# A change to a kernel

A Trainium2 kernel in raw Bass. Each change is traced through the code before it is run; then its result is given, and at the end why.

## The inputs

From the reference program:

~~~python
kernel_name = 'mk_conv_seq_d1_conv_nchw256_a8ae09'
_drawn_inputs = setup_inputs
def setup_inputs(seed: int = 0):
    np.random.seed(seed)
    _w = jnp.asarray
    def _rec_inputs():
        import jax
        import jax.numpy as jnp
        _gk = jax.random.key(seed)
        x = -0.000125 + 0.9999 * jax.random.normal(jax.random.fold_in(_gk, 1), (8, 256, 128, 128), jnp.float32)
        return x
    x = _rec_inputs()
    def _L0_conv_setup():
        import jax, jax.numpy as jnp
        import numpy as np
        M = 7
        EPS = 1e-08
        def _aniso_kernels(params):
            theta = jnp.arctan2(params[:, 0], params[:, 1]) / 2.0 + jnp.pi / 2.0
            lam1 = jnp.exp(params[:, 2])
            lam2 = 1.0 / (lam1 + EPS)
            lin = jnp.linspace(-(M // 2), M // 2, M, dtype=params.dtype)
            yy, xx = jnp.meshgrid(lin, lin, indexing='ij')
            cos_t = jnp.cos(theta)[:, None, None]
            sin_t = jnp.sin(theta)[:, None, None]
            x_rot = xx * cos_t + yy * sin_t
            y_rot = -xx * sin_t + yy * cos_t
            k = jnp.exp(-(x_rot ** 2 / (2.0 * lam1[:, None, None] ** 2) + y_rot ** 2 / (2.0 * lam2[:, None, None] ** 2)))
            return k / (k.sum(axis=(1, 2), keepdims=True) + EPS)
        key = jax.random.key(seed)
        ks = jax.random.split(key, 6)
        B, C, H, W = (8, 256, 128, 128)
        return {'x': jax.random.normal(ks[0], (B, C, H, W), dtype=jnp.float32), 'w1': jax.random.normal(ks[1], (M * M, 32), dtype=jnp.float32) * 0.1, 'b1': jnp.zeros((32,), dtype=jnp.float32), 'w2': jax.random.normal(ks[2], (32, 3), dtype=jnp.float32) * 0.1, 'b2': jnp.zeros((3,), dtype=jnp.float32), 'wr': jax.random.normal(ks[3], (256, 256), dtype=jnp.float32) * (1.0 / 16.0)}
    _L0_conv_all = _L0_conv_setup()
    _L0_conv_in = {k: v for k, v in _L0_conv_all.items() if k in ('w1', 'b1', 'w2', 'b2', 'wr', )}
    del _L0_conv_all
    return {
        "x": x,
        "L0_conv_w1": _L0_conv_in["w1"],
        "L0_conv_b1": _L0_conv_in["b1"],
        "L0_conv_w2": _L0_conv_in["w2"],
        "L0_conv_b2": _L0_conv_in["b2"],
        "L0_conv_wr": _L0_conv_in["wr"],
    }
def setup_inputs(seed=0):
    import zlib
    import numpy as np
    out = dict(_drawn_inputs(seed))
    spreads = {'L0_conv_b1': (0.0, 0.324), 'L0_conv_b2': (0.0, 0.1)}
    factors = {'L0_conv_w1': 4.141}
    for name, (base, spread) in spreads.items():
        noise = np.random.default_rng([zlib.crc32(name.encode()), seed]).standard_normal(out[name].shape)
        drawn = base * np.exp(spread * noise) if base else spread * noise
        out[name] = jnp.asarray(drawn.astype(out[name].dtype))
    for name, factor in factors.items():
        out[name] = (out[name] * factor).astype(out[name].dtype)
    return out
~~~

## The kernel

This version passes the check below. Parts that the changes do not touch are left out, as marked.

~~~python
from contextlib import ExitStack
import numpy as np
import concourse.bass as bass
from concourse import mybir
F32 = mybir.dt.float32
ALU = mybir.AluOpType
ACT = mybir.ActivationFunctionType
AX = mybir.AxisListType
P = 128
NB, C, H, W = 8, 256, 128, 128
KS = 7
R = 3
EPS = 1e-8
TH = 2.0 * np.pi / 128
CH = C // P
NR = 7
FG = C // 32
ROWS = 4
TILES = H // ROWS
UNITS = TILES // 2
TOTAL = NB * TILES
SLOTS = 4 * UNITS
XS = 4
ZS = 4
RS = 16
CN = 32
OG = 16
GI = C // OG
CENTRE_PAIRS = 25
GLAG = 3
EARLY = 4
FRONT_PLACE = [[0, 1, 2, 3, 4, 5, 0, 1], [4, 5, 0, 1, 4, 5, 0, 1]]
def front_place(b, g):
    return FRONT_PLACE[b][g] if b < 2 else g % 2
def front_loads(b, g):
    return 1 + sum(front_place(bb, gg) == front_place(b, g) for bb in range(b + 1) for gg in range(FG)
                   if (bb, gg) < (b, g))
def place_before(b, g):
    k = b * FG + g
    for i in range(k - 1, -1, -1):
        if front_place(*divmod(i, FG)) == front_place(b, g):
            return divmod(i, FG)
TERMS = [(0, 1, 0, 1, 1), (0, -1, 1, 1, 2), (0, 1, 0, 2, 3), (0, -1, 1, 2, 4), (0, 1, 0, 3, 5), (0, -1, 1, 3, 6),
         (1, 1, 0, 1, 0), (1, 2, 0, 2, 1), (1, -2, 1, 2, 2), (1, 2, 0, 3, 3), (1, -2, 1, 3, 4),
         (2, -1, 1, 1, 0), (2, -2, 0, 2, 2), (2, -2, 1, 2, 1), (2, -2, 0, 3, 4), (2, -2, 1, 3, 3),
         (3, 1, 0, 2, 0), (3, 2, 0, 3, 1), (3, -2, 1, 3, 2),
         (4, -1, 1, 2, 0), (4, -2, 0, 3, 2), (4, -2, 1, 3, 1),
         (5, 1, 0, 3, 0), (6, -1, 1, 3, 0)]
SCALES = [-1, 1, -2, 2]
def term_rounds():
    rounds, left = [], list(TERMS)
    while left:
        seen, now = set(), []
        for t in list(left):
            if t[0] not in seen:
                seen.add(t[0])
                now.append(t)
                left.remove(t)
        rounds.append(now)
    return rounds
ROUNDS = term_rounds()
AT_SPEC, AT_FREQ, AT_HID, AT_PAR, AT_EPS, AT_EPST, AT_TAB, AT_WKN, AT_KN, AT_KAP = 0, 1, 6, 9, 15, 16, 18, 20, 22, 24
AT_BT = {2: 0, 4: 1, 7: 2, 10: 3}
AT_BM = {3: 0, 5: 1, 8: 2, 11: 3}
AT_INIT = {36: 0, 37: 1, 38: 2, 39: 3}
AT_RAW = {12 + 7 * g: g for g in range(FG)}
AT_TURN = {14 + 7 * g: g for g in range(FG)}
AT_LOAD = {7 * g + 2 * i: (g, i) for g in range(FG) for i in range(4)}
AT_ROUND = {19 + i // 2: range(i, i + 2) for i in range(0, len(TERMS), 2)}
FLAT = [t for now in ROUNDS for t in now]
AT_PAD = {41: 0, 42: 1, 46: 2, 50: 3}
AT_GT = {43: 0, 44: 1, 48: 2, 52: 3}
FIRST_RAW = {5: 0, 8: 1, 11: 2, 13: 3, 15: 4, 17: 5, 19: 6, 22: 7}
FIRST_TURN = {10: 0, 12: 1, 14: 2, 16: 3, 18: 4, 20: 5, 23: 6, 25: 7}
FIRST_MIX = {30: 0, 32: 1, 55: 2, 59: 3}
def a_order():
    items = []
    for p in range(-1, NB - 1):
        q, f = p + 1, p + 2
        for s in range(SLOTS):
            for at, name in ((AT_SPEC, "spec"), (AT_FREQ, "freq"), (AT_HID, "hid"), (AT_PAR, "par"), (AT_EPS, "eps"),
                             (AT_EPST, "epst"), (AT_TAB, "tab"), (AT_WKN, "wkn"), (AT_KN, "kn"), (AT_KAP, "kap")):
                if s == at:
                    items.append((name, q, 0))
            for at, name in ((AT_BT, "bt"), (AT_BM, "bm"), (AT_INIT, "init"), (AT_GT, "gt")):
                if s in at:
                    items.append((name, q, at[s]))
            for at, name in ((AT_RAW, "raw"), (AT_TURN, "turn")):
                if s in at and 2 <= f < NB:
                    items.append((name, f, at[s]))
    return {item: i for i, item in enumerate(items)}
def waves(sign):
    n = np.arange(P)
    s = np.where(n % 2 == 1, float(sign), 1.0)
    cols = [s]
    for q in range(1, R + 1):
        cols += [s * np.cos(TH * q * n), s * np.sin(TH * q * n)]
    return np.stack(cols, 1)
def wrapped():
    v = np.zeros((KS, NR, NR), complex)
    def wave(q, s):
        u = np.zeros(NR, complex)
        if q == 0:
            u[0] = 1
        else:
            u[2 * abs(q) - 1] = 1
            u[2 * abs(q)] = s * 1j * np.sign(q)
        return u
    for j in range(-R, R + 1):
        for q in range(-R, R + 1):
            src = q + j
# ... lines 112 to 114 left out
CORNER_PAIRS = [(a, b) for a in range(R + 1, KS) for b in range(KS)]
GAMMA_ORDER = np.arange(C).reshape(4, 4, 4, 4).transpose(0, 2, 1, 3).reshape(C)
def tables():
# ... lines 118 to 128 left out
    v = wrapped()
    corner = np.zeros((49, len(CORNER_PAIRS), 49))
    for i, (a, b) in enumerate(CORNER_PAIRS):
        for aa, bb in ((a, b), (KS - 1 - a, KS - 1 - b)) if b != R else ():
            t = np.einsum("rp,sq->pqrs", v[aa], v[bb]).real
            corner[:, i, :] += t.reshape(49, 49)
    fold = np.zeros((32 + KS, NR, P))
    for row, s, part, j, p in TERMS:
        fold[32 * part + j + R, row, :] += -s / P * nyq[:, p]
    spread_m = np.zeros((NR, NR, NR, P))
# ... lines 139 to 173 left out
def build(nc, xn_d, xc_d, xm_d, w1a, w1b, b1, w2, b2, wrt, wrg, tab, out):
    with ExitStack() as ctx:
        def sb(name, shape, dt=F32):
            return ctx.enter_context(nc.sbuf_tensor(name, shape, dt))
        def sem(name):
            return ctx.enter_context(nc.semaphore(name))
        res = sb("res", [P, RS, ROWS, C])
        zs = sb("zs", [P, ZS, ROWS, C])
        xc = sb("xc", [P, XS, CH, ROWS * P])
        xn = sb("xn", [P, 2, 4, 8, P])
        turned = sb("turned", [P, GI, P])
        gd = sb("gd", [P, NR, C])
# ... lines 186 to 196 left out
        grid = sb("grid_sb", [P, 2, 63])
        corner = sb("corner_sb", [49, len(CORNER_PAIRS), 49])
        ident = sb("ident_sb", [P, P])
        fold = sb("fold_sb", [32 + KS, NR, P])
# ... lines 201 to 211 left out
        pc = sb("pc", [P, 40])
        kn = sb("kn", [P, len(SCALES), 6])
        cen = sb("cen", [CENTRE_PAIRS, 1])
        hid = sb("hid", [32, 1])
# ... lines 216 to 225 left out
        padded = bmix[:, :].rearrange("p (o r) -> p o r", r=8)
        corner_terms = gd[0:49, :, :].rearrange("p r o -> p (r o)")[:, 0:len(CORNER_PAIRS) * 49]\
            .rearrange("p (i f) -> p i f", f=49)
        places = [xn[:, 0, :, :, :], xn[:, 1, :, :, :]]
        places += [res[:, 4 * k:4 * k + 4, :, :].rearrange("p t n o -> p t (n o)").rearrange("p t (c m) -> p t c m", m=P)
                   for k in range(4)]
        ps = ctx.enter_context(nc.psum_tensor("ps", [P, 8, 512], F32))
        A = 7
        D = 6
# ... lines 235 to 239 left out
        xc_in = [sem(f"xc_in{i}") for i in range(XS)]
        xm_in = [sem(f"xm_in{i}") for i in range(RS)]
        stored = [sem(f"stored{i}") for i in range(RS)]
        a_mm, a_read = sem("a_mm"), sem("a_read")
        z_mm, z_sb = sem("z_mm"), sem("z_sb")
# ... lines 245 to 252 left out
        expo_set, exp_set, kern_set = sem("expo_set"), sem("exp_set"), sem("kern_set")
        tab_set, cmap_set = sem("tab_set"), sem("cmap_set")
        gamma_done, pad_set = sem("gamma_done"), sem("pad_set")
        dve_step = sem("dve_step")
# ... lines 257 to 261 left out
        CONST_READY = 16 * len(consts)
        MEMSETS = 4
        at_a = a_order()
        def front_used(engine, b, g):
            if b < 2:
                engine.wait_ge(pre_mm, b * FG + g + 1)
            else:
                engine.wait_ge(a_mm, at_a["raw", b, g] + 1)
        def gam_before(u):
            return min(4 * (u + GLAG), GI * 4 * NB)
        block_ctx = ctx.enter_context(nc.Block())
        @block_ctx.sync
        def _(sp):
            def load_piece(b, g, i):
                if i == 0 and place_before(b, g):
                    front_used(sp, *place_before(b, g))
                at, c = front_place(b, g), 32 * g + 8 * i
                sp.dma_start(places[at][:, i, :, :], xn_d[b, :, c:c + 8, :]).then_inc(xn_in[at], 16)
            def load_front(b, g):
                for i in range(4):
                    load_piece(b, g, i)
            def load_mix(t):
                if t >= XS:
                    sp.wait_ge(z_mm, 2 * (t - XS) + 2)
                sp.dma_start(xc[:, t % XS, :, :], xc_d[t // TILES, t % TILES]).then_inc(xc_in[t % XS], 16)
            def load_res(t):
                if t >= RS:
                    sp.wait_ge(stored[t % RS], 16 * (t // RS))
                elif t % 4 == 0:
                    front_used(sp, *[divmod(k, FG) for k in range(2 * FG)
                                     if front_place(*divmod(k, FG)) == 2 + t // 4][-1])
                n = ROWS * (t % TILES)
                sp.dma_start(res[:, t % RS, :, :], xm_d[t // TILES, :, n:n + ROWS, :]).then_inc(xm_in[t % RS], 16)
            for dst, src in first_consts:
                sp.dma_start(dst[:], src).then_inc(first_in, 16)
            for g in range(FG):
                load_front(0, g)
                if g == 5:
                    for dst, src in consts:
                        sp.dma_start(dst[:], src).then_inc(const_in, 16)
            for g in range(6):
                load_front(1, g)
            for t in range(XS):
                load_mix(t)
            for g in range(6, FG):
                load_front(1, g)
            for t in range(RS):
                load_res(t)
            for t in range(TOTAL):
                p, s = t // TILES, 2 * (t % TILES)
                if t + XS < TOTAL:
                    load_mix(t + XS)
                if RS <= t + 13 < TOTAL:
                    load_res(t + 13)
                if p + 2 < NB:
                    for at in (s, s + 1):
                        if at in AT_LOAD:
                            load_piece(p + 2, *AT_LOAD[at])
        @block_ctx.gpsimd
        def _(pool):
            for t in range(TOTAL):
                pool.wait_ge(y_set, 4 * (t + 1))
                pool.wait_ge(gam_add, GI * (t // 8 + 1))
                v = res[:, t % RS, :, :]
                nc.gpsimd.tensor_tensor(v, v, zs[:, t % ZS, :, :], ALU.add).then_inc(r_add, 1)
                pool.wait_ge(r_add, t + 1)
                n = ROWS * (t % TILES)
                pool.dma_start(out[t // TILES, :, n:n + ROWS, :], v).then_inc(stored[t % RS], 16)
            for s in range(RS):
                pool.wait_ge(stored[s], 16 * (TOTAL // RS))
        @block_ctx.tensor
        def _(pe):
            mm = nc.tensor.matmul
            tr = nc.tensor.transpose
            def bank_free(name, b, i=0):
                n = at_a[name, b, i]
                if n:
                    pe.wait_ge(a_read, n)
            def front_project(b, g):
                pe.wait_ge(xn_in[front_place(b, g)], 64 * front_loads(b, g))
                bank_free("raw", b, g)
                for a in range(2):
                    for j in range(4):
                        last = mm(ps[32 * j:32 * j + 32, A, :], proj[:, a, :], xn[:, g % 2, :, 2 * j + a, :],
                                  start=(a == 0), stop=(a == 1))
                last.then_inc(a_mm, 1)
            def first_project(b, g):
                k = b * FG + g
                pe.wait_ge(xn_in[front_place(b, g)], 64 * front_loads(b, g))
                if k >= 2:
                    pe.wait_ge(pre_sb, k - 1)
                for a in range(2):
                    for j in range(4):
                        last = mm(ps[32 * j:32 * j + 32, k % 2, :], proj[:, a, :],
                                  places[front_place(b, g)][:, :, 2 * j + a, :], start=(a == 0), stop=(a == 1))
                last.then_inc(pre_mm, 1)
            def first_turn(b, g):
                k = b * FG + g
                pe.wait_ge(pre_sb, k + 1)
                if k >= 2:
                    pe.wait_ge(pre_beta, k - 1)
                for i in range(4):
                    last = tr(ps[:, 2 + k % 2, P * i:P * (i + 1)], dsb[:, k % 2, P * i:P * (i + 1)], ident[:])
                last.then_inc(pre_turn, 1)
            def front_turn(b, g):
                bank_free("turn", b, g)
                for i in range(4):
                    last = tr(ps[:, A, P * i:P * (i + 1)], raw[:, P * i:P * (i + 1)], ident[:])
                last.then_inc(a_mm, 1)
            def mix(t, pair):
                if pair == 0:
                    pe.wait_ge(xc_in[t % XS], 16 * (t // XS + 1))
                if t >= 1:
                    pe.wait_ge(z_sb, 2 * t - 1 + pair)
                else:
                    pe.wait_ge(pre_sb, 2 * FG)
                for i in range(2):
                    n = 2 * pair + i
                    for h in range(CH):
                        last = mm(ps[:, pair, C * i:C * (i + 1)], xc[:, t % XS, h, P * n:P * (n + 1)],
                                  wrt_sb[:, h, :], start=(h == 0), stop=(h == CH - 1))
                last.then_inc(z_mm, 1)
            def clear_delta():
                zeros = kn8[:, 0, 0:64, :].rearrange("p n s -> p (n s)")
                mm(ps[:, D, :], zeros[:, 0:P], zeros, start=True, stop=True)
            def project(u):
                b, first = divmod(8 * u, H)
                pe.wait_ge(z_sb, 4 * u + 4)
                if u >= 1:
                    pe.wait_ge(d_sb, u)
                for e in range(2):
                    for j in range(4):
                        last = mm(ps[32 * j:32 * j + 8, D, C * e:C * (e + 1)], kn8[:, b % 2, first + 4 * e + j, :],
                                  zs[:, (2 * u + e) % ZS, j, :], start=True, stop=True)
                last.then_inc(d_mm, 1)
            def spread(u):
                pe.wait_ge(d_sb, u + 1)
                pe.wait_ge(gam_add, gam_before(u + 1))
                if u >= 1:
                    pe.wait_ge(y_set, 8 * u)
                for e in range(2):
                    for j in range(4):
                        last = mm(ps[:, 2 + j, C * e:C * (e + 1)], expand[32 * j:32 * j + 8, :],
                                  dsb[32 * j:32 * j + 8, u % 2, C * e:C * (e + 1)], start=True, stop=True)
                last.then_inc(q_mm, 1)
            def gamma_spread(u):
                chunk, v = divmod(u + GLAG, 4)
                if chunk >= NB * 4:
                    return
                b, ci = divmod(chunk, 4)
                if u >= 1:
                    pe.wait_ge(y_set, 8 * u)
                if u == -GLAG:
                    pe.wait_ge(pre_beta, 2 * FG)
                pe.wait_ge(a_read, at_a["gt", b, v] + 1)
                if gam_before(u) > 0:
                    pe.wait_ge(gam_add, gam_before(u))
                for i in range(4):
                    for j in range(4):
                        rows = slice(32 * j, 32 * j + 32)
                        tile = ps[:, 2 + j, :].rearrange("p (n o) -> p n o", o=OG)
                        last = mm(tile[:, :, 4 * i:4 * i + 4], turned[rows, 4 * v + i, :], comb[rows, ci, :],
                                  start=True, stop=True)
                last.then_inc(gam_mm, 1)
            def slot(p, s):
                q, f = p + 1, p + 2
                if q < NB:
                    chain(q, s)
                if f == 1:
                    if s in FIRST_RAW:
                        first_project(f, FIRST_RAW[s])
                    if s in FIRST_TURN:
                        first_turn(f, FIRST_TURN[s])
                    if s in FIRST_MIX:
                        mix(FIRST_MIX[s], 0)
                        mix(FIRST_MIX[s], 1)
                elif f < NB:
                    if s in AT_RAW:
                        front_project(f, AT_RAW[s])
                    if s in AT_TURN:
                        front_turn(f, AT_TURN[s])
            def chain(q, s):
                if s == AT_SPEC:
                    bank_free("spec", q)
                    for j in range(4):
                        last = mm(ps[32 * j:32 * j + 32, A, :], waves_m[:, 0, :],
                                  beta[:, 2 * j:2 * j + 2, :].rearrange("p r o -> p (r o)"), start=True, stop=True)
                    last.then_inc(a_mm, 1)
                if s == AT_FREQ:
                    bank_free("freq", q)
                    for r in range(2):
                        last = mm(ps[0:32 + CENTRE_PAIRS, A, 0:C], freq[:, r, :], raw[:, C * r:C * (r + 1)],
                                  start=(r == 0), stop=(r == 1))
                    last.then_inc(a_mm, 1)
                if s in AT_BT:
                    i = AT_BT[s]
                    bank_free("bt", q, i)
                    for r in range(2 * i, min(2 * i + 2, NR)):
# ... lines 460 to 462 left out
                    last.then_inc(a_mm, 1)
                if s in AT_BM:
                    i = AT_BM[s]
                    bank_free("bm", q, i)
                    for r in range(2 * i, min(2 * i + 2, NR)):
# ... lines 468 to 471 left out
                    last.then_inc(a_mm, 1)
                if s == AT_HID:
                    bank_free("hid", q)
                    pe.wait_ge(cen_set, q + 1)
                    mm(ps[0:32, A, 0:1], w1a_sb[:], cen[:], start=True, stop=False)
                    mm(ps[0:32, A, 0:1], w1b_sb[:], cen[0:CENTRE_PAIRS - 1, :],
                       start=False, stop=True).then_inc(a_mm, 1)
                if s == AT_PAR:
                    bank_free("par", q)
                    pe.wait_ge(hid_set, q + 1)
                    mm(ps[:, A, 0:3], hid_rep[:], w2_sb[:], start=True, stop=False)
                    mm(ps[:, A, 0:3], ones[0:1, :], b2_sb[:], start=False, stop=True).then_inc(a_mm, 1)
                if s == AT_EPS:
                    bank_free("eps", q)
                    for j in range(4):
                        last = mm(ps[32 * j:32 * j + 32, A, :], waves_m[:, 1, :], bmix[:, 512 * j:512 * j + 512],
                                  start=True, stop=True)
                    last.then_inc(a_mm, 1)
                if s == AT_EPST:
                    bank_free("epst", q)
                    for r in range(2):
                        last = mm(ps[0:49, A, 0:C], gather[:, r, :], raw[:, C * r:C * (r + 1)],
                                  start=(r == 0), stop=(r == 1))
                    last.then_inc(a_mm, 1)
                if s == AT_TAB:
                    bank_free("tab", q)
                    pe.wait_ge(kern_set, q + 1)
# ... lines 499 to 503 left out
                    last.then_inc(a_mm, 1)
                if s == AT_WKN:
                    bank_free("wkn", q)
                    pe.wait_ge(tab_set, q + 1)
# ... lines 508 to 511 left out
                    last.then_inc(a_mm, 1)
                if s == AT_KN:
                    bank_free("kn", q)
                    for r in range(3, NR):
                        last = mm(ps[:, A, H * (r - 3):H * (r - 2)], fold[:, r, :], ks2[:], start=True, stop=True)
                    last.then_inc(a_mm, 1)
                if s == AT_KAP:
                    bank_free("kap", q)
                    pe.wait_ge(cmap_set, q + 1)
                    mm(ps[0:49, A, 0:C], cmap[:], eps_t[:], start=True, stop=True).then_inc(a_mm, 1)
                if s in AT_INIT:
                    i = AT_INIT[s]
                    bank_free("init", q, i)
                    for r in range(2 * i, min(2 * i + 2, NR)):
                        last = mm(ps[:, A, C * (r % 2):C * (r % 2 + 1)], spread_m[:, r, :], kap[:], start=True, stop=True)
                    last.then_inc(a_mm, 1)
                if s in AT_GT:
                    v = AT_GT[s]
                    bank_free("gt", q, v)
                    pe.wait_ge(pad_set, 4 * q + v + 1)
                    for i in range(4):
                        idx = 4 * v + i
                        src = padded[:, OG * idx:OG * (idx + 1), :].rearrange("p o r -> p (o r)")
                        last = tr(ps[:, A, P * i:P * (i + 1)], src, ident[:])
                    last.then_inc(a_mm, 1)
            pe.wait_ge(first_in, 16 * len(first_consts))
            for g in range(FG):
                first_project(0, g)
                if g >= 1:
                    first_turn(0, g - 1)
            first_turn(0, FG - 1)
            pe.wait_ge(pre_beta, FG)
            pe.wait_ge(const_in, CONST_READY)
            pe.wait_ge(const_set, MEMSETS)
            clear_delta()
            for u in range(-UNITS, NB * UNITS):
                p, s = u // UNITS, 4 * (u % UNITS)
                if 2 * u >= EARLY:
                    mix(2 * u, 0)
                slot(p, s)
                if 2 * u >= EARLY:
                    mix(2 * u, 1)
                if u >= 1:
                    spread(u - 1)
                slot(p, s + 1)
                if 2 * u >= EARLY:
                    mix(2 * u + 1, 0)
                slot(p, s + 2)
                if 2 * u >= EARLY:
                    mix(2 * u + 1, 1)
                if u >= -GLAG:
                    gamma_spread(u)
                slot(p, s + 3)
                if u >= 0:
                    project(u)
            spread(NB * UNITS - 1)
        @block_ctx.scalar
        def _(act):
            def copy(o, i):
                return nc.scalar.activation(o, i, ACT.Copy)
            def bank_full(name, b, i=0):
                act.wait_ge(a_mm, at_a[name, b, i] + 1)
            def front_raw(b, g):
                bank_full("raw", b, g)
                copy(raw[:], ps[:, A, :]).then_inc(a_read, 1)
            def front_turned(b, g):
                bank_full("turn", b, g)
                copy(beta[:, :, 32 * g:32 * (g + 1)],
                     ps[:, A, :].rearrange("p (c r) -> p r c", r=16)[:, 0:2 * NR, :]).then_inc(a_read, 1)
            def first_raw(b, g):
                k = b * FG + g
                act.wait_ge(pre_mm, k + 1)
                if k >= 2:
                    act.wait_ge(pre_turn, k - 1)
                copy(dsb[:, k % 2, :], ps[:, k % 2, :]).then_inc(pre_sb, 1)
            def first_turned(b, g):
                k = b * FG + g
                act.wait_ge(pre_turn, k + 1)
                copy(beta[:, :, 32 * g:32 * (g + 1)],
                     ps[:, 2 + k % 2, :].rearrange("p (c r) -> p r c", r=16)[:, 0:2 * NR, :]).then_inc(pre_beta, 1)
            def z_rows(t, pair):
                act.wait_ge(z_mm, 2 * t + pair + 1)
                if t >= ZS:
                    act.wait_ge(r_add, t - ZS + 1)
                copy(zs[:, t % ZS, 2 * pair:2 * pair + 2, :], ps[:, pair, :].rearrange("p (n o) -> p n o", n=2))\
                    .then_inc(z_sb, 1)
            def delta_rows(u):
                act.wait_ge(d_mm, u + 1)
                if u >= 2:
                    act.wait_ge(q_mm, u - 1)
                copy(dsb[:, u % 2, :], ps[:, D, :]).then_inc(d_sb, 1)
            def chain(q, s):
                if s in AT_BT:
                    i = AT_BT[s]
                    width = 512 if i < 3 else 256
                    bank_full("bt", q, i)
                    copy(raw[:, 0:width], ps[:, A, 0:width]).then_inc(a_read, 1)
                if s in AT_BM:
                    i = AT_BM[s]
                    width = 512 if i < 3 else 256
                    bank_full("bm", q, i)
                    copy(bmix[:, 512 * i:512 * i + width], ps[:, A, 0:width]).then_inc(a_read, 1)
                if s == AT_SPEC:
                    bank_full("spec", q)
                    copy(raw[:], ps[:, A, :]).then_inc(a_read, 1)
                if s == AT_FREQ:
                    bank_full("freq", q)
                    nc.scalar.activation(power[:], ps[0:32 + CENTRE_PAIRS, A, 0:C], ACT.Square).then_inc(a_read, 1)
                if s == AT_FREQ + 2:
                    act.wait_ge(power_set, q + 1)
                    nc.scalar.activation(power[0:CENTRE_PAIRS, :], power[0:CENTRE_PAIRS, :], ACT.Sqrt,
                                         scale=(1.0 / (P * C)) ** 2).then_inc(mag_set, 1)
                if s == AT_PAR + 1:
                    act.wait_ge(rsq_set, q + 1)
                    nc.scalar.activation(pc[:, 14:15], pc[:, 13:14], ACT.Sqrt).then_inc(rad_set, 1)
                if s == AT_PAR + 3:
                    act.wait_ge(hsq_set, q + 1)
                    nc.scalar.activation(pc[:, 20:21], pc[:, 19:20], ACT.Sqrt).then_inc(half_set, 1)
                    nc.scalar.activation(pc[:, 27:28], pc[:, 2:3], ACT.Exp).then_inc(lam_set, 1)
                if s == AT_PAR + 6:
                    act.wait_ge(expo_set, q + 1)
                    nc.scalar.activation(g4[:], g3[:], ACT.Exp, scale=-1.0).then_inc(exp_set, 1)
                if s == AT_EPS:
                    bank_full("eps", q)
                    copy(raw[:], ps[:, A, :]).then_inc(a_read, 1)
                if s == AT_EPST:
                    bank_full("epst", q)
                    copy(eps_t[:], ps[0:49, A, 0:C]).then_inc(a_read, 1)
                if s == AT_WKN:
                    bank_full("wkn", q)
                    copy(wt[:, q % 2, :], ps[:, A, 0:H])
                    copy(kn8[:, q % 2, :, 0:3].rearrange("p n r -> p r n"),
                         ps[:, A, H:4 * H].rearrange("p (r n) -> p r n", r=3)).then_inc(a_read, 1)
                if s == AT_KN:
                    bank_full("kn", q)
                    copy(kn8[:, q % 2, :, 3:7].rearrange("p n r -> p r n"),
                         ps[:, A, :].rearrange("p (r n) -> p r n", r=4)).then_inc(a_read, 1)
                if s == AT_KAP:
                    bank_full("kap", q)
                    copy(kap[:], ps[0:49, A, 0:C]).then_inc(a_read, 1)
                if s in AT_PAD:
                    v = AT_PAD[s]
                    act.wait_ge(gamma_done, q + 1)
                    copy(padded[:, 64 * v:64 * v + 64, 0:NR].rearrange("p o r -> p r o"),
                         gd[:, :, 64 * v:64 * v + 64]).then_inc(pad_set, 1)
                if s in AT_GT:
                    v = AT_GT[s]
                    bank_full("gt", q, v)
                    copy(turned[:, 4 * v:4 * v + 4, :], ps[:, A, :].rearrange("p (i m) -> p i m", m=P))\
                        .then_inc(a_read, 1)
            def slot(p, s):
                q, f = p + 1, p + 2
                if q < NB:
                    chain(q, s)
                if f == 1:
                    if s in FIRST_RAW:
                        first_raw(f, FIRST_RAW[s])
                    if s in FIRST_TURN:
                        first_turned(f, FIRST_TURN[s])
                    if s in FIRST_MIX:
                        z_rows(FIRST_MIX[s], 0)
                        z_rows(FIRST_MIX[s], 1)
                elif f < NB:
                    if s in AT_RAW:
                        front_raw(f, AT_RAW[s])
                    if s in AT_TURN:
                        front_turned(f, AT_TURN[s])
            for g in range(FG):
                first_raw(0, g)
                if g >= 1:
                    first_turned(0, g - 1)
            first_turned(0, FG - 1)
            for u in range(-UNITS, NB * UNITS):
                p, s = u // UNITS, 4 * (u % UNITS)
                if u >= 1:
                    delta_rows(u - 1)
                for i in range(4):
                    if 2 * u >= EARLY:
                        z_rows(2 * u + i // 2, i % 2)
                    slot(p, s + i)
            delta_rows(NB * UNITS - 1)
        @block_ctx.vector
        def _(dve):
# ... lines 695 to 697 left out
            def mark(ins):
                step[0] += 1
                ins.then_inc(dve_step, 1)
            def settle():
                dve.wait_ge(dve_step, step[0])
            def link(ins):
                mark(ins)
                settle()
# ... lines 706 to 708 left out
            nc.vector.memset(ks2[:], 0.0).then_inc(const_set, 1)
            dve.wait_ge(const_in, CONST_READY)
            dve.wait_ge(const_set, MEMSETS)
            def col(i, j=None):
                return pc[:, i:(i + 1 if j is None else j)]
            def bank_full(name, b, i=0):
                dve.wait_ge(a_mm, at_a[name, b, i] + 1)
            def total_power(k):
                dve.wait_ge(a_read, at_a["freq", k, 0] + 1)
                real, imag = power[0:CENTRE_PAIRS, :], power[32:32 + CENTRE_PAIRS, :]
                tt(real, real, imag, ALU.add).then_inc(power_set, 1)
            def centre(k):
                dve.wait_ge(mag_set, k + 1)
                nc.vector.tensor_reduce(cen[:], power[0:CENTRE_PAIRS, :], AX.X, ALU.add).then_inc(cen_set, 1)
            def hidden(k):
                bank_full("hid", k)
                ts(hid[:], ps[0:32, A, 0:1], b1_sb[:], 0.0, ALU.add, ALU.max).then_inc(a_read, 1)
                dve.wait_ge(a_read, at_a["hid", k, 0] + 1)
                ts(hid_rep[:], ones[:], hid[:], None, ALU.mult).then_inc(hid_set, 1)
            def direction(k):
                bank_full("par", k)
                cp(col(0, 3), ps[:, A, 0:3]).then_inc(a_read, 1)
                dve.wait_ge(a_read, at_a["par", k, 0] + 1)
                link(stt(col(3, 5), col(0, 2), -1.0, col(0, 2), ALU.mult, ALU.max))
                link(tt(col(5), col(3), col(4), ALU.max))
                link(ts(col(6), col(5), 0.0, None, ALU.is_equal))
                link(tt(col(7), col(5), col(6), ALU.add))
                link(nc.vector.reciprocal(col(8), col(7)))
                link(ts(col(9, 11), col(0, 2), col(8), None, ALU.mult))
                link(tt(col(10), col(10), col(6), ALU.add))
                link(tt(col(11, 13), col(9, 11), col(9, 11), ALU.mult))
                tt(col(13), col(11), col(12), ALU.add).then_inc(rsq_set, 1)
            def half_angle(k):
                dve.wait_ge(rad_set, k + 1)
                link(nc.vector.reciprocal(col(15), col(14)))
                link(ts(col(16, 18), col(9, 11), col(15), None, ALU.mult))
                link(stt(col(18), col(17), -1.0, col(17), ALU.mult, ALU.max))
                ts(col(19), col(18), 0.5, 0.5, ALU.mult, ALU.add).then_inc(hsq_set, 1)
            def exponents(k):
                dve.wait_ge(half_set, k + 1)
                dve.wait_ge(lam_set, k + 1)
                link(nc.vector.reciprocal(col(21), col(20)))
                link(stt(col(22), col(16), 0.5, col(21), ALU.mult, ALU.mult))
                mark(ts(col(23), col(17), 0.0, None, ALU.is_ge))
                mark(tt(col(24), col(20), col(22), ALU.subtract))
                mark(tt(col(28), col(27), col(27), ALU.mult))
                mark(ts(col(30), col(27), EPS, None, ALU.add))
                settle()
                mark(stt(col(25), col(24), col(23), col(22), ALU.mult, ALU.add))
                mark(stt(col(26), col(24), col(23), col(20), ALU.mult, ALU.subtract))
                mark(ts(col(28), col(28), 2.0, None, ALU.mult))
                mark(nc.vector.reciprocal(col(31), col(30)))
                settle()
                mark(nc.vector.reciprocal(col(29), col(28)))
                mark(tt(col(32), col(31), col(31), ALU.mult))
                mark(ts(g1[:], grid[:, 1, :], col(25), None, ALU.mult))
                mark(ts(g2[:], grid[:, 0, :], col(25), None, ALU.mult))
                settle()
                mark(ts(col(32), col(32), 2.0, None, ALU.mult))
                mark(stt(g3[:], grid[:, 0, :], col(26), g1[:], ALU.mult, ALU.add))
                mark(stt(g4[:], grid[:, 1, :], col(26), g2[:], ALU.mult, ALU.subtract))
                settle()
                mark(nc.vector.reciprocal(col(33), col(32)))
                mark(tt(g1[:], g3[:], g3[:], ALU.mult))
                mark(tt(g2[:], g4[:], g4[:], ALU.mult))
                settle()
                link(ts(g2[:], g2[:], col(33), None, ALU.mult))
                stt(g3[:], g1[:], col(29), g2[:], ALU.mult, ALU.add).then_inc(expo_set, 1)
            def normalise(k):
                dve.wait_ge(exp_set, k + 1)
                link(nc.vector.tensor_reduce(col(34), g4[:, 0:49], AX.X, ALU.add))
                link(ts(col(35), col(34), EPS, None, ALU.add))
                link(nc.vector.reciprocal(col(36), col(35)))
                ts(kern[:], g4[:], col(36), None, ALU.mult).then_inc(kern_set, 1)
            def corner_map(k):
                dve.wait_ge(kern_set, k + 1)
                if k >= 1:
                    dve.wait_ge(pad_set, 4 * k)
                first = KS * (R + 1)
                weights = kern[0:49, first:49].unsqueeze(2).broadcast_to([49, len(CORNER_PAIRS), 49])
                link(tt(corner_terms, corner[:], weights, ALU.mult))
                nc.vector.tensor_reduce(cmap[:], corner_terms.rearrange("p i f -> p f i"), AX.X, ALU.add)\
                    .then_inc(cmap_set, 1)
            def scale_tables(k):
                bank_full("tab", k)
                mark(cp(ptab[:, 0, :], ps[0:KS, A, P:2 * P]))
                mark(ts(ptab[:, 1, :], ps[0:KS, A, 2 * P:3 * P], -1.0, None, ALU.mult))
                for t in range(2):
                    mark(cp(ks2[32 * t:32 * t + KS, :], ps[32 * t:32 * t + KS, A, 384:512]))
                src = ps[:, A, 0:16].rearrange("p (t d) -> p t d", t=2)[:, :, 4:7]
                for i, s in enumerate(SCALES):
                    mark(ts(kn[:, i, :].rearrange("p (t d) -> p t d", t=2), src, s / P, None, ALU.mult))
                settle()
                dve.sem_inc(tab_set, 1)
                dve.sem_inc(a_read, 1)
            def gamma(k, terms):
                settle()
                for i in terms:
                    row, s, part, j, p = FLAT[i]
                    kv = kn[:, SCALES.index(-s), 3 * part + j - 1:3 * part + j]
                    if row in [term[0] for term in FLAT[:i]]:
                        mark(stt(gd[:, row, :], bm_rows[:, p, :], kv, gd[:, row, :], ALU.mult, ALU.add))
                    else:
                        mark(tt(gd[:, row, :], bm_rows[:, p, :], kv.broadcast_to([P, C]), ALU.mult))
            def corner_part(k, i):
                rows = slice(2 * i, min(2 * i + 2, NR))
                bank_full("init", k, i)
                settle()
                tt(gd[:, rows, :], gd[:, rows, :],
                   ps[:, A, 0:C * (rows.stop - rows.start)].rearrange("p (r o) -> p r o", o=C), ALU.add)\
                    .then_inc(a_read, 1)
                if i == 3:
                    dve.wait_ge(a_read, at_a["init", k, 3] + 1)
                    nc.vector.memset(padded[:, :, NR:8], 0.0).then_inc(gamma_done, 1)
            def weigh(u):
                b, first = divmod(8 * u, H)
                dve.wait_ge(q_mm, u + 1)
                if first == 0:
                    dve.wait_ge(a_read, at_a["kn", b, 0] + 1)
                for e in range(2):
                    for j in range(4):
                        n = first + 4 * e + j
                        v = zs[:, (2 * u + e) % ZS, j, :]
                        stt(v, v, wt[:, b % 2, n:n + 1], ps[:, 2 + j, C * e:C * (e + 1)],
                            ALU.mult, ALU.add).then_inc(y_set, 1)
            def gamma_add(u, i):
                chunk, v = divmod(u + GLAG, 4)
                if chunk >= NB * 4:
                    return
                if (v, i) == (0, 0):
                    for t in range(8 * chunk, 8 * chunk + 8):
                        dve.wait_ge(xm_in[t % RS], 16 * (t // RS + 1))
                dve.wait_ge(gam_mm, u + GLAG + 1)
                first, o = 8 * chunk % RS, OG * (4 * v + i)
                rows = res[:, first:first + 8, :, :].rearrange("p t n o -> p (t n) o")[:, :, o:o + OG]
                tt(rows, rows, ps[:, 2 + i, :].rearrange("p (n o) -> p n o", o=OG), ALU.add).then_inc(gam_add, 1)
            def small(k, s):
                if s == AT_FREQ + 1:
                    total_power(k)
                if s == AT_FREQ + 3:
                    centre(k)
                if s == AT_HID:
                    hidden(k)
                if s == AT_PAR:
                    direction(k)
                if s == AT_PAR + 2:
                    half_angle(k)
                if s == AT_PAR + 4:
                    exponents(k)
                if s == AT_PAR + 7:
                    normalise(k)
                if s == AT_PAR + 8:
                    corner_map(k)
                if s == AT_TAB:
                    scale_tables(k)
                if s in AT_ROUND:
                    gamma(k, AT_ROUND[s])
                if s in AT_INIT:
                    corner_part(k, AT_INIT[s])
            def slot(p, s):
                if p + 1 < NB:
                    small(p + 1, s)
            for u in range(-UNITS, NB * UNITS):
                p, s = u // UNITS, 4 * (u % UNITS)
                slot(p, s)
                if u >= 1:
                    weigh(u - 1)
                slot(p, s + 1)
                slot(p, s + 2)
                if u >= -GLAG:
                    for i in range(4):
                        gamma_add(u, i)
                slot(p, s + 3)
            weigh(NB * UNITS - 1)
def kernel(x, L0_conv_w1, L0_conv_b1, L0_conv_w2, L0_conv_b2, L0_conv_wr):
    import concourse.bacc as bacc
    from concourse.bass_utils import run_bass_kernel_spmd
    x = np.asarray(x)
    w1 = np.asarray(L0_conv_w1)
    mid = 24
    wr = np.ascontiguousarray(np.asarray(L0_conv_wr).T.reshape(CH, P, C).transpose(1, 0, 2))
    tiles = x.reshape(NB, CH, P, TILES, ROWS * W)
    arrays = {
        "xn": np.ascontiguousarray(x.transpose(0, 2, 1, 3)),
        "xc": np.ascontiguousarray(tiles.transpose(0, 3, 2, 1, 4)),
        "xm": np.ascontiguousarray(x.transpose(0, 3, 2, 1)),
        "w1a": np.ascontiguousarray(np.concatenate([w1[mid + 1:], w1[mid:mid + 1]])),
        "w1b": np.ascontiguousarray(w1[mid - 1::-1]),
        "b1": np.ascontiguousarray(np.asarray(L0_conv_b1).reshape(32, 1)),
        "w2": np.ascontiguousarray(L0_conv_w2),
        "b2": np.ascontiguousarray(np.asarray(L0_conv_b2).reshape(1, 3)),
        "wrt": wr,
        "wrg": np.ascontiguousarray(wr[:, :, GAMMA_ORDER]),
    }
    arrays.update(tables())
    nc = bacc.Bacc("TRN2", target_bir_lowering=False, num_devices=1)
    aps = {n: nc.dram_tensor(f"in_{n}", a.shape, mybir.dt.from_np(a.dtype), kind="ExternalInput").ap()
           for n, a in arrays.items()}
    out = nc.dram_tensor("out", (NB, W, H, C), F32, kind="ExternalOutput").ap()
    own = {n: aps[n] for n in ("w1a", "w1b", "b1", "w2", "b2", "wrt", "wrg")}
    tab = {n: a for n, a in aps.items() if n not in own and n not in ("xn", "xc", "xm")}
    build(nc, xn_d=aps["xn"], xc_d=aps["xc"], xm_d=aps["xm"], **own, tab=tab, out=out)
    r = run_bass_kernel_spmd(nc, [{f"in_{n}": a for n, a in arrays.items()}], core_ids=[0])
    return np.ascontiguousarray(r.results[0]["out"].transpose(0, 3, 2, 1))
~~~

## The check

Each version is built for the chip and then run in the instruction-level simulator with its race detector on. The run must end, and the outputs must be finite and agree with the reference within bounds. A version can fail by a data race, a semaphore race, a deadlock, NaN or inf, wrong values, a read of memory that it has not written, or a refusal by the build. The simulator fills memory that was never written with NaN and refuses most reads of bytes that still belong to an earlier tile.

## Change 1, to the kernel above

~~~diff
--- before.py
+++ after.py
@@ -59,20 +59,21 @@
         rounds.append(now)
     return rounds
 ROUNDS = term_rounds()
-AT_SPEC, AT_FREQ, AT_HID, AT_PAR, AT_EPS, AT_EPST, AT_TAB, AT_WKN, AT_KN, AT_KAP = 0, 1, 6, 9, 15, 16, 18, 20, 22, 24
-AT_BT = {2: 0, 4: 1, 7: 2, 10: 3}
-AT_BM = {3: 0, 5: 1, 8: 2, 11: 3}
-AT_INIT = {36: 0, 37: 1, 38: 2, 39: 3}
-AT_RAW = {12 + 7 * g: g for g in range(FG)}
-AT_TURN = {14 + 7 * g: g for g in range(FG)}
+AT_SPEC, AT_FREQ, AT_HID, AT_PAR, AT_EPS, AT_EPST, AT_TAB, AT_WKN, AT_KN, AT_KAP = 0, 1, 8, 12, 16, 18, 23, 25, 26, 30
+AT_BT = {2: 0, 4: 1, 6: 2, 10: 3}
+AT_BM = {3: 0, 5: 1, 7: 2, 11: 3}
+AT_INIT = {37: 0, 41: 1, 43: 2, 47: 3}
+AT_RAW = {14: 0, 19: 1, 27: 2, 33: 3, 39: 4, 45: 5, 52: 6, 58: 7}
+AT_TURN = {15: 0, 20: 1, 28: 2, 34: 3, 40: 4, 46: 5, 53: 6, 59: 7}
 AT_LOAD = {7 * g + 2 * i: (g, i) for g in range(FG) for i in range(4)}
-AT_ROUND = {19 + i // 2: range(i, i + 2) for i in range(0, len(TERMS), 2)}
+AT_ROUND = {25 + i // 2: range(i, i + 2) for i in range(0, len(TERMS), 2)}
 FLAT = [t for now in ROUNDS for t in now]
-AT_PAD = {41: 0, 42: 1, 46: 2, 50: 3}
-AT_GT = {43: 0, 44: 1, 48: 2, 52: 3}
+AT_PAD = {49: 0, 52: 1, 54: 2, 57: 3}
+AT_GT = {51: 0, 54: 1, 56: 2, 61: 3}
+AT_TOTAL, AT_MAG, AT_CENTRE, AT_RAD, AT_HALF, AT_LAM, AT_EXPO, AT_EXP, AT_NORM, AT_CMAP = 3, 5, 6, 15, 16, 18, 19, 21, 22, 24
 FIRST_RAW = {5: 0, 8: 1, 11: 2, 13: 3, 15: 4, 17: 5, 19: 6, 22: 7}
 FIRST_TURN = {10: 0, 12: 1, 14: 2, 16: 3, 18: 4, 20: 5, 23: 6, 25: 7}
-FIRST_MIX = {30: 0, 32: 1, 55: 2, 59: 3}
+FIRST_MIX = {32: 0, 40: 1, 50: 2, 58: 3}
 def a_order():
     items = []
     for p in range(-1, NB - 1):
@@ -309,10 +310,10 @@
                 load_res(t)
             for t in range(TOTAL):
                 p, s = t // TILES, 2 * (t % TILES)
+                if RS <= t + 13 < TOTAL:
+                    load_res(t + 13)
                 if t + XS < TOTAL:
                     load_mix(t + XS)
-                if RS <= t + 13 < TOTAL:
-                    load_res(t + 13)
                 if p + 2 < NB:
                     for at in (s, s + 1):
                         if at in AT_LOAD:
@@ -548,19 +549,19 @@
                 p, s = u // UNITS, 4 * (u % UNITS)
                 if 2 * u >= EARLY:
                     mix(2 * u, 0)
+                if u >= 1:
+                    spread(u - 1)
                 slot(p, s)
                 if 2 * u >= EARLY:
                     mix(2 * u, 1)
-                if u >= 1:
-                    spread(u - 1)
                 slot(p, s + 1)
                 if 2 * u >= EARLY:
                     mix(2 * u + 1, 0)
+                if u >= -GLAG:
+                    gamma_spread(u)
                 slot(p, s + 2)
                 if 2 * u >= EARLY:
                     mix(2 * u + 1, 1)
-                if u >= -GLAG:
-                    gamma_spread(u)
                 slot(p, s + 3)
                 if u >= 0:
                     project(u)
@@ -617,18 +618,18 @@
                 if s == AT_FREQ:
                     bank_full("freq", q)
                     nc.scalar.activation(power[:], ps[0:32 + CENTRE_PAIRS, A, 0:C], ACT.Square).then_inc(a_read, 1)
-                if s == AT_FREQ + 2:
+                if s == AT_MAG:
                     act.wait_ge(power_set, q + 1)
                     nc.scalar.activation(power[0:CENTRE_PAIRS, :], power[0:CENTRE_PAIRS, :], ACT.Sqrt,
                                          scale=(1.0 / (P * C)) ** 2).then_inc(mag_set, 1)
-                if s == AT_PAR + 1:
+                if s == AT_RAD:
                     act.wait_ge(rsq_set, q + 1)
                     nc.scalar.activation(pc[:, 14:15], pc[:, 13:14], ACT.Sqrt).then_inc(rad_set, 1)
-                if s == AT_PAR + 3:
+                if s == AT_LAM:
                     act.wait_ge(hsq_set, q + 1)
                     nc.scalar.activation(pc[:, 20:21], pc[:, 19:20], ACT.Sqrt).then_inc(half_set, 1)
                     nc.scalar.activation(pc[:, 27:28], pc[:, 2:3], ACT.Exp).then_inc(lam_set, 1)
-                if s == AT_PAR + 6:
+                if s == AT_EXP:
                     act.wait_ge(expo_set, q + 1)
                     nc.scalar.activation(g4[:], g3[:], ACT.Exp, scale=-1.0).then_inc(exp_set, 1)
                 if s == AT_EPS:
@@ -843,21 +844,21 @@
                 rows = res[:, first:first + 8, :, :].rearrange("p t n o -> p (t n) o")[:, :, o:o + OG]
                 tt(rows, rows, ps[:, 2 + i, :].rearrange("p (n o) -> p n o", o=OG), ALU.add).then_inc(gam_add, 1)
             def small(k, s):
-                if s == AT_FREQ + 1:
+                if s == AT_TOTAL:
                     total_power(k)
-                if s == AT_FREQ + 3:
+                if s == AT_CENTRE:
                     centre(k)
                 if s == AT_HID:
                     hidden(k)
                 if s == AT_PAR:
                     direction(k)
-                if s == AT_PAR + 2:
+                if s == AT_HALF:
                     half_angle(k)
-                if s == AT_PAR + 4:
+                if s == AT_EXPO:
                     exponents(k)
-                if s == AT_PAR + 7:
+                if s == AT_NORM:
                     normalise(k)
-                if s == AT_PAR + 8:
+                if s == AT_CMAP:
                     corner_map(k)
                 if s == AT_TAB:
                     scale_tables(k)
@@ -870,14 +871,14 @@
                     small(p + 1, s)
             for u in range(-UNITS, NB * UNITS):
                 p, s = u // UNITS, 4 * (u % UNITS)
-                slot(p, s)
                 if u >= 1:
                     weigh(u - 1)
+                slot(p, s)
                 slot(p, s + 1)
-                slot(p, s + 2)
                 if u >= -GLAG:
                     for i in range(4):
                         gamma_add(u, i)
+                slot(p, s + 2)
                 slot(p, s + 3)
             weigh(NB * UNITS - 1)
 def kernel(x, L0_conv_w1, L0_conv_b1, L0_conv_w2, L0_conv_b2, L0_conv_wr):
~~~

### Trace

1. The hunks in the diff's order.
- Schedule constants: nearly every slot of the chain, front, pad, gamma and first-mix items moves. This touches PSUM bank A (7), `raw`, `beta`, `bmix`/`padded`, `gd`, `turned`, `a_mm` and `a_read`. Ten names `AT_TOTAL`…`AT_CMAP` are added.
- sync: `load_res(t + 13)` moves ahead of `load_mix(t + XS)`.
- tensor: `spread(u - 1)` moves ahead of `slot(p, s)`, and `gamma_spread(u)` ahead of slot s+2. These use banks 2–5.
- scalar: `AT_MAG`, `AT_RAD`, `AT_LAM`, `AT_EXP` replace the offsets.
- vector `small`: six stages get new names and slots.
- vector loop: `weigh(u - 1)` moves ahead of slot s, and `gamma_add` ahead of slot s+2.

2. Can two bank A items share a slot or disagree with `a_order`? In order: spec 0, freq 1, bt 2, bm 3, bt 4, bm 5, bt 6, bm 7, hid 8, bt 10, bm 11, par 12, raw 14, turn 15, eps 16, epst 18, raw 19, turn 20, tab 23, wkn 25, kn 26, raw 27, turn 28, kap 30, raw 33, turn 34, init 37, raw 39, turn 40, init 41, 43, raw 45, turn 46, init 47, gt 51, raw 52, turn 53, gt 54, 56, raw 58, turn 59, gt 61. All are distinct. `a_order` walks the slots the same way, and each producer waits `pe.wait_ge(a_read, n)` for every earlier reader. The numbering holds.

3. `raw` is one buffer. Its pairs are spec/freq, each bt/bm, each raw/turn, and eps 16/epst 18; nothing falls between a pair. The next ACT write waits on `a_mm` of a later PE item, after the old reads, since the Trainium skill's tensor page says matmuls complete in program order. `raw` stays safe.

4. `beta`: the last bt stays at slot 10. The first `front_turned` moves from 14 to 15, and `FIRST_TURN` 10 follows `chain` within its slot on PE and ACT. The bt operands are left out; if they read `beta`, the ACT copy of bt 3 still precedes the rewrite.

5. Does the small chain still run forward? `total_power` 3 follows Square 1; Sqrt 5 waits `power_set`; centre 6 waits `mag_set`; PE hid 8 waits `cen_set`; PE par 12 waits `hid_set` from DVE slot 8. Direction 12, ACT rad 15, half 16, ACT lam 18, exponents 19, ACT exp 21, normalise 22, PE tab 23 (`kern_set`), scale_tables 23, wkn 25 (`tab_set`), corner_map 24, kap 30 (`cmap_set`), init 37. Each wait has its increment at an earlier slot, or on the same slot from a PE item issued without that reader. `AT_HALF` is used on DVE only and `AT_LAM` on ACT only, matching the former offsets.

6. Gamma rounds: 24 terms in pairs give slots 25 to 36. The scales `kn` come at 23, so they are written first. `corner_part` runs at 37, 41, 43, 47, after all terms. `gamma_done` comes at 47; ACT pad 0 at 49 waits for it. Pads 49, 52, 54, 57 precede gt 51, 54, 56, 61; in slot 54 pad 2 and gt 1 are independent. `padded` aliases `bmix`: eps read it at 16, the gamma terms by 36, and `bm` of the next batch writes at slot 3 after gt 61. This ordering closes.

7. `corner_map` and `scale_tables` swap order. `corner_terms` is a view of `gd` rows 0 to 5. Formerly reduce (17), scale_tables with `settle()` (18), gamma (19). Now scale_tables (23), corner_map (24), gamma (25). The reduce increments `cmap_set`, not `dve_step`, so the `settle()` in `gamma` does not wait for it, and the first `tt(gd[:, row, :], ...)` follows immediately. Is this an unordered write over a read? Both instructions are on VectorE. The Trainium skill's vector page calls the queue strict FIFO and says the next op does not start until the pipe is empty; the stale case it measures is a read after a write. Here the earlier instruction only reads `gd` and the later only writes it, so its reads come before the write. The one write of `gd` before the reduce is linked and settled. No cross-engine reader is involved. This is the closest margin in the change: the order rests on the engine's own order, no longer on a semaphore.

8. `turned`: for batch b, `gamma_spread` at u = 16b+9…16b+12 makes the last reads of v = 0…3 (slots 36 to 51 of p = b). The new gt copies come at 51, 54, 56, 61, after those PE reads, via `a_mm`. First reads of the next batch: u = 16b+13 issues after slot 53, with gt 0 at 51; u = 16b+14 after 57, with gt 1 at 54; u = 16b+15 after 61, with gt 2 at 56; u = 16b+16 in the next pass, with gt 3 at 61. At the first trip u = -3 the wait on `at_a["gt", 0, 0] + 1` is met from slot 51. The earlier issue does not overtake its input.

9. Banks 2–5. PE unit u: `spread(u-1)` needs `d_sb` ≥ u (ACT `delta_rows(u-1)`, first in unit u), `gam_add` ≥ 4(u+3) (DVE `gamma_add(u-1)`) and `y_set` ≥ 8(u-1) (`weigh(u-2)`). All are earlier. Then DVE `weigh(u-1)` waits `q_mm` u, and `gamma_spread(u)` waits `y_set` 8u, then `gamma_add(u)`. The engine orders agree: spread, weigh, slots s and s+1, gamma_spread, gamma_add. Trips u = 1 (`gam_add` 16, `y_set` 0), u = 64 (268, 504) and the last `spread(127)` (`gam_add` capped at 512, `y_set` 1016) are satisfiable; no cycle.

10. Does the sync swap block? At t = 3, `load_res(16)` waits for tile 0 stored: `weigh(0)` at unit 1 needs only early tiles 0–3 through project(0). `load_mix(7)` then follows, needed in unit 3. Generally at t the wait is for tile t-3, whose weigh follows spread at most in unit t//2, while xc tile t+4 is needed two units later. For chunk c, `gamma_add` at u = 4c-3 needs tile 8c+7, issued at t = 8c-6 after tile 8c-9 is stored; `weigh(4c-5)` ran in unit 4c-4. It advances.

11. Front loads: piece 0 of g waits raw of g-2. Load slots 14, 21, 28, 35, 42, 49 against raw 14, 19, 27, 33, 39, 45: never later. At slot 14 (t' = 7) sync has already issued xc through tile 11, so PE reaches raw 0. Last pieces at 6, 13, 20, 27, 34, 41, 48, 55 precede raw 14, 19, 27, 33, 39, 45, 52, 58.

12. `FIRST_MIX` 32, 40, 50, 58: `pre_sb` 16 arrives at slot 22, and four `zs` slots hold tiles 0–3. ACT uses the same dictionary. Tile 3 at 58 precedes project(0) and its tail. `zs` reuse by tile 4 waits `r_add` 1; GpSimd's add supplies it after `weigh(0)` in DVE unit 1. Good.

13. `kn8`/`wt` parity: written at 25–26 into q%2. The last `weigh` of the old parity ran at the start of p, before `tab_set` at 23, on which wkn waits. `weigh` for a new batch keeps its `kn` wait. No new operand or space appears.

14. No failing access follows from the printed lines. The riskiest new adjacency is the reduce over `corner_terms` against the first gamma write, closed by VectorE's in-order execution of a read before a write; a stricter detector would report a race there. The forecast is a pass.

Verdict before the run: it passes the check (chance of passing: 74 in 100).

### Result

The version failed with a data race.

~~~text
RaceCondition: Single-core race (core 0)
WRITE(gd) without proper synchronization with prior op READ(gd) which is DVE instruction #58, but this WRITE is only synchronized with DVE instructions through #57.
Prior Instruction I-15272 : DVE TensorReduce wait:S[dve_step]>=44 out=[dt.float32@cmap_set:[[49, 49], [1, 49]]] in=[dt.float32@gd_set:[[1792, 49], [1, 49], [49, 21]]] op=AluOpType.add axis=AxisListType.X  update:S[cmap_set]++1
Current Instruction I-15274 : DVE TensorTensor wait:S[dve_step]>=44 out=[dt.float32@gd_set:[[1792, 128], [1, 256]]] in=[dt.float32@bmix_set+256:[[2048, 128], [1, 256]], dt.float32@kn_set:[[24, 128], [0, 256]]] op=AluOpType.mult  update:S[dve_step]++1
~~~

## Trying a fix

Step 7 found this pair but wrongly let engine order close it. The prior READ is #58, the `cmap_set` reduce I-15272; the WRITE, I-15274, is ordered only through #57 by `dve_step` 44. VectorE must wait for the reduce's own `cmap_set` increment before `gamma` overwrites `gd`.

~~~diff
--- before.py
+++ after.py
@@ -791,4 +791,5 @@
                 nc.vector.tensor_reduce(cmap[:], corner_terms.rearrange("p i f -> p f i"), AX.X, ALU.add)\
                     .then_inc(cmap_set, 1)
+                dve.wait_ge(cmap_set, k + 1)
             def scale_tables(k):
                 bank_full("tab", k)
~~~

The reduce of batch k raises `cmap_set` to k + 1, so the added wait holds every later VectorE instruction, the first `gamma` write included, until #58 has finished. Its only producer precedes it on the same queue, so it adds no cycle. PE still waits for the same count and nothing lowers it. The remaining risk is a second race elsewhere in the moved schedule, particularly through left-out operands; the printed chains look ordered. Chance of passing: 86 in 100.

The patched version passed the check.

The run confirms that the order on `cmap_set` ends the race and that no other fault shows under the check; the patched version was not run on a chip. The patch cures the fault. It gives up no part of the change and no printed overlap: after `corner_map` at slot 24, VectorE's next compute instruction is the gamma write at slot 25. The same wait in `gamma`, after `settle()`, would also do. The increment need not be the reduce's own, as the try has it: a wait for a mark that a later VectorE instruction makes covers the reduce too, as before the change.

## Why change 1 failed

The rule comes from the message: a VectorE write over bytes that an earlier VectorE instruction reads needs a wait that covers that read, or an explicit drain.

For k = 0, direction marks 8, half_angle 3, exponents 21, normalise 3, scale_tables 8 and the linked multiply 1, 44 in all. Before the change the multiply made 36 at slot 17 and the eight marks of scale_tables, after the reduce, made 44 at slot 18, so the same `settle()` also covered the reduce. With the two stages swapped, the multiply itself makes the last mark.

Harm on a chip is unclear. The Trainium skill's vector page measures a stale read after a write, not this order, and warns that an op that is not held starts earlier.

The trace in hindsight. Step 7 found the exact pair, and saw that "The reduce increments `cmap_set`, not `dve_step`". It then closed it with "its reads come before the write", as if engine order satisfied the detector. It also took from the vector page that the next op waits for an empty pipe, passing over that page's words that an op not held starts earlier.

The printed code showed the discipline: `link`, `mark` and `settle` put semaphore waits between dependent VectorE instructions. That the cover was lost could be read from 23 against 24.

Step 7 also misstates the view: 21 times 49 is 1029 elements, so with 256 per row it touches `gd` rows 0 to 4, not 0 to 5. The words "strict FIFO" that it credits to the vector page stand on the tensor page. Step 14 named the pair and a stricter detector, yet still forecast a pass. The patched version showed no second fault.

To carry over. When rescheduling swaps two stages on VectorE, recount which instruction meets the next shared-counter wait. A last read that signals a different semaphore needs, to satisfy this checker, a wait that covers it or an explicit drain before its buffer is overwritten: for example a wait on its own semaphore, or on a mark that a later compute instruction of the same engine makes.
